# A change to a kernel

A Trainium2 kernel in raw Bass. Each change is traced through the code before it is run; then its result is given, and at the end why.

## The reference

~~~python
import numpy as np
import jax
import jax.numpy as jnp
def _softmax(x, axis=-1):
    return jax.nn.softmax(x, axis=axis)
def _gelu(x):
    return jax.nn.gelu(x, approximate=True)
def _silu(x):
    return jax.nn.silu(x)
def _sigmoid(x):
    return jax.nn.sigmoid(x)
def _layernorm(x, axis=-1, eps=1e-05):
    m = jnp.mean(x, axis=axis, keepdims=True)
    v = jnp.var(x, axis=axis, keepdims=True)
    return (x - m) / jnp.sqrt(v + eps)
def _scatter_add(tgt, idx, src, axis=0):
    return tgt.at[idx].add(src)
def _segment_sum(src, seg, n):
    return jax.ops.segment_sum(src, seg, n)
kernel_name = 'mk_rec_standalone_d1_rec_r8_6adf0b'
def setup_inputs(seed: int=0):
    np.random.seed(seed)
    _w = jnp.asarray
    def _rec_inputs():
        import jax
        import jax.numpy as jnp
        _rk = jax.random.key(seed)
        r_x = -0.000611745 + 1.00059 * jax.random.normal(jax.random.fold_in(_rk, 1), (512, 39, 64), jnp.float32)
        return r_x
    r_x = _rec_inputs()
    def _L0_rec_setup():
        import jax, jax.numpy as jnp
        import numpy as np
        B, M, D = (1024, 39, 64)
        H1, H2 = (128, 128)
        def _cin_forward(x, Ws):
            x0 = x
            h = x
            outs = []
            for W in Ws:
                h = jnp.einsum('bid,bjd,ijh->bhd', x0, h, W)
                outs.append(h)
            out = jnp.concatenate(outs, axis=1)
            return out.sum(axis=-1)
        key = jax.random.key(seed)
        kx, k0, k1 = jax.random.split(key, 3)
        x = jax.random.normal(kx, (B, M, D), dtype=jnp.float32)
        W0 = jax.random.uniform(k0, (M, M, H1), minval=-0.05, maxval=0.05, dtype=jnp.float32)
        W1 = jax.random.uniform(k1, (M, H1, H2), minval=-0.05, maxval=0.05, dtype=jnp.float32)
        return {'x': x, 'W0': W0, 'W1': W1}
    _L0_rec_all = _L0_rec_setup()
    _L0_rec_in = {k: v for k, v in _L0_rec_all.items() if k in ('W0', 'W1')}
    del _L0_rec_all
    return {'r_x': r_x, 'L0_rec_W0': _L0_rec_in['W0'], 'L0_rec_W1': _L0_rec_in['W1']}
def reference(r_x, L0_rec_W0, L0_rec_W1):
    import jax
    import jax.numpy as jnp
    def _L0_rec_ref(x, W0, W1):
        import jax, jax.numpy as jnp
        import numpy as np
        B, M, D = (1024, 39, 64)
        H1, H2 = (128, 128)
        def _cin_forward(x, Ws):
            x0 = x
            h = x
            outs = []
            for W in Ws:
                h = jnp.einsum('bid,bjd,ijh->bhd', x0, h, W)
                outs.append(h)
            out = jnp.concatenate(outs, axis=1)
            return out.sum(axis=-1)
        return _cin_forward(x, (W0, W1))
    y = _L0_rec_ref(r_x, L0_rec_W0, L0_rec_W1)
    return y
_drawn_inputs = setup_inputs
def setup_inputs(seed=0):
    import zlib
    import numpy as np
    out = dict(_drawn_inputs(seed))
    spreads = {}
    factors = {}
    for name, (base, spread) in spreads.items():
        noise = np.random.default_rng([zlib.crc32(name.encode()), seed]).standard_normal(out[name].shape)
        drawn = base * np.exp(spread * noise) if base else spread * noise
        out[name] = jnp.asarray(drawn.astype(out[name].dtype))
    for name, factor in factors.items():
        out[name] = (out[name] * factor).astype(out[name].dtype)
    return out
~~~

## The kernel

This version passes the check below.

~~~python
from contextlib import ExitStack
import concourse.bass as bass
from concourse import mybir
F32 = mybir.dt.float32
ALU = mybir.AluOpType
FIELDS = 39
ONE = 39
HALF = 20
QUARTER = 10
EIGHTH = 5
W_ROWS = 110
X_ROWS = 100
TRI0 = 20
RECT0 = 60
def w_pairs(half):
    base = half * HALF
    rows = [(base + f, base + f) for f in range(HALF)]
    rows += [(base + EIGHTH * e + j, base + EIGHTH * e + k) for e in range(4) for k in range(1, EIGHTH) for j in range(k)]
    rows += [(base + QUARTER * q + a, base + QUARTER * q + EIGHTH + c)
             for q in range(2) for a in range(EIGHTH) for c in range(EIGHTH)]
    assert len(rows) == W_ROWS
    return rows
def x_pairs(half):
    base = half * HALF
    return [(base + a, base + QUARTER + c) for a in range(QUARTER) for c in range(QUARTER)]
def cin_kernel(nc: bass.Bass, x_dense: bass.AP, x_single: bass.AP, w0_square: bass.AP, w0_rows: bass.AP,
               w1: bass.AP, c1_one: bass.AP, c1_first: bass.AP, c1_second: bass.AP, out: bass.AP):
    P, ALL_PAIRS, SLOTS = x_dense.shape
    HID = w1.shape[2]
    PAIRS = 64
    HALF_PAIRS = PAIRS // 2
    BATCHES = ALL_PAIRS // PAIRS
    B = 2 * PAIRS
    BANK = 512
    RING = 7
    PROD = HALF_PAIRS * W_ROWS
    PRODS = 3
    TILES = 4
    WORDS = 53120
    assert SLOTS == 40 and B == P == HID == 128
    ctx = ExitStack()
    with ctx:
        def sem(name):
            return ctx.enter_context(nc.semaphore(name))
        arena = ctx.enter_context(nc.sbuf_tensor("arena", [P, WORDS], F32))
        used = [0]
        def take(words):
            at = used[0]
            used[0] += words
            assert used[0] <= WORDS
            return at
        def view(start, *dims, rows=(0, P)):
            ap = [[WORDS, rows[1] - rows[0]]] + [[step, count] for step, count in dims]
            return bass.AP(arena, rows[0] * WORDS + start, ap)
        c_w0 = [take(SLOTS * HID)]
        c_xa0 = take(HALF * HID)
        c_w0.append(take(SLOTS * HID))
        c_xb0 = take(HALF * 2 * HID)
        s_w0 = take(SLOTS * B)
        s_x0 = take(21 * B)
        prod0 = [take(PROD) for _ in range(PRODS)]
        single0 = take(2 * PAIRS * SLOTS)
        dense0 = [take(HALF_PAIRS * SLOTS) for _ in range(4)]
        ident0 = take(HID)
        out_sb0 = take(2 * HID)
        one_c0 = take(TILES * HID)
        w1_0 = take(FIELDS * HID)
        w0_row0 = take(2 * (W_ROWS + X_ROWS))
        PAIR_ROWS = W_ROWS + X_ROWS
        OTHERS = [FIELDS - HALF, HALF]
        Y_WIDTH = [HALF * n + QUARTER * QUARTER for n in OTHERS]
        w0_raw0 = dense0[0]
        w0_row_raw0 = w0_raw0 + SLOTS * SLOTS
        assert w0_row_raw0 + 4 * PAIR_ROWS <= dense0[2]
        w0_sym0 = c_xa0
        y0 = [c_w0[1], prod0[0]]
        assert y0[0] + HALF * Y_WIDTH[0] <= s_w0 and y0[1] + HALF * Y_WIDTH[1] <= single0
        z_other0 = [s_w0, c_w0[1]]
        z_own0 = [s_w0 + OTHERS[0] * PAIR_ROWS, dense0[2]]
        one_second0 = z_own0[0] + HALF * W_ROWS
        assert one_second0 + TILES * HID <= prod0[0] and z_own0[1] + HALF * W_ROWS <= ident0
        assert z_other0[1] + OTHERS[1] * PAIR_ROWS <= c_xb0
        c1_second0 = prod0[2]
        banks = [ctx.enter_context(nc.psum_tensor(f"stage{i}", [P, BANK], F32)) for i in range(RING)]
        out_ps = ctx.enter_context(nc.psum_tensor("out_ps", [P, BANK], F32))
        ident_zeroed = sem("ident_zeroed")
        ident_ready = sem("ident_ready")
        single_zeroed = sem("single_zeroed")
        z_zeroed = sem("z_zeroed")
        w0_loaded = sem("w0_loaded")
        w0_ready = sem("w0_ready")
        w1_loaded = [sem(f"w1_loaded{i}") for i in range(3)]
        one_loaded = sem("one_loaded")
        one_ready = sem("one_ready")
        c1_first_loaded = sem("c1_first_loaded")
        c1_second_loaded = sem("c1_second_loaded")
        c1_ready = sem("c1_ready")
        z_ready = sem("z_ready")
        filled = sem("filled")
        emptied = sem("emptied")
        dense_loaded = [sem(f"dense_loaded{i}") for i in range(4)]
        single_loaded = [sem(f"single_loaded{i}") for i in range(2)]
        prod_ready = sem("prod_ready")
        batch_done = sem("batch_done")
        out_copied = sem("out_copied")
        out_stored = sem("out_stored")
        W1_PIECES = [(0, 10), (10, 20), (20, FIELDS)]
        PASSES = BATCHES * TILES
        UNITS = 2 * PASSES
        ROWS = [W_ROWS, X_ROWS, W_ROWS, X_ROWS + 9]
        FIRST = [0, 20, 0, 0]
        COUNT = [SLOTS, 20, SLOTS, 21]
        GROUP = [6, 12, 6, 12]
        LAG = 12
        def groups(tile):
            return [(t, min(GROUP[tile], PAIRS - t)) for t in range(0, PAIRS, GROUP[tile])]
        def in_fours(kind, n):
            return [(kind, i, min(4, n - i)) for i in range(0, n, 4)]
        def weight_banks(half):
            own = FIELDS - OTHERS[half]
            return in_fours("x", OTHERS[half]) + in_fours("other", OTHERS[half]) + in_fours("own", own)
        def first_field(half, kind):
            return HALF * (half if kind == "own" else 1 - half)
        def slot_of(field):
            return field if field < HALF else field + 1
        SETUP_BANKS = FIELDS + sum(len(weight_banks(h)) for h in range(2))
        def banks_through(p):
            counts = [len(groups(t)) for t in range(TILES)]
            return SETUP_BANKS + (p + 1) // TILES * sum(counts) + sum(counts[:(p + 1) % TILES])
        def banks_through_unit(u):
            p, hf = divmod(u, 2)
            if hf:
                return banks_through(p)
            return banks_through(p - 1) + (HALF_PAIRS - 1) // GROUP[p % TILES] + 1
        block = ctx.enter_context(nc.Block())
        @block.gpsimd
        def _(pool):
            ident = view(ident0, (1, HID))
            nc.gpsimd.memset(ident, 0.0).then_inc(ident_zeroed, 1)
            pool.wait_ge(ident_zeroed, 1)
            nc.gpsimd.affine_select(out=ident, in_=ident, compare_op=ALU.not_equal, fill=1.0, base=0,
                                    pattern=[[-1, HID]], channel_multiplier=1).then_inc(ident_ready, 1)
            for h in range(2):
                nc.gpsimd.memset(view(z_own0[h], (1, HALF * W_ROWS)), 0.0).then_inc(z_zeroed, 1)
            nc.gpsimd.memset(view(y0[1] + (HALF - 1) * Y_WIDTH[1], (1, Y_WIDTH[1])), 0.0).then_inc(z_zeroed, 1)
            nc.gpsimd.memset(view(single0, (1, 2 * PAIRS * SLOTS)), 0.0).then_inc(single_zeroed, 1)
        @block.sync
        def _(sp):
            def load_dense(n, hf):
                slot = 2 * (n % 2) + hf
                t0 = n * PAIRS + hf * HALF_PAIRS
                sp.dma_start(view(dense0[slot], (SLOTS, HALF_PAIRS), (1, SLOTS)), x_dense[:, t0:t0 + HALF_PAIRS, :])\
                    .then_inc(dense_loaded[slot], 16)
            def load_single(n, hf):
                t0 = n * PAIRS + hf * HALF_PAIRS
                for s in range(2):
                    rows = (s * P // 2, (s + 1) * P // 2)
                    sp.dma_start(view(single0 + (s * PAIRS + hf * HALF_PAIRS) * SLOTS, (SLOTS, HALF_PAIRS), (1, SLOTS),
                                      rows=rows), x_single[rows[0]:rows[1], t0:t0 + HALF_PAIRS, :])\
                        .then_inc(single_loaded[hf], 16)
            sp.dma_start(view(w0_raw0, (1, SLOTS * SLOTS)), w0_square).then_inc(w0_loaded, 16)
            sp.dma_start(view(w0_row_raw0, (1, 4 * PAIR_ROWS)), w0_rows).then_inc(w0_loaded, 16)
            for i, (f0, f1) in enumerate(W1_PIECES):
                sp.dma_start(view(w1_0 + f0 * HID, (HID, f1 - f0), (1, HID)), w1[:, f0:f1, :])\
                    .then_inc(w1_loaded[i], 16)
            sp.dma_start(view(one_c0, (HID, TILES), (1, HID)), c1_one[0]).then_inc(one_loaded, 16)
            sp.dma_start(view(one_second0, (HID, TILES), (1, HID)), c1_one[1]).then_inc(one_loaded, 16)
            sp.wait_ge(w0_ready, 2)
            for hf in range(2):
                load_dense(0, hf)
            sp.wait_ge(single_zeroed, 1)
            for hf in range(2):
                load_single(0, hf)
            sp.wait_ge(z_ready, 1)
            sp.dma_start(view(c_xb0, (2 * HID, HALF), (1, 2 * HID)), c1_first).then_inc(c1_first_loaded, 16)
            sp.wait_ge(z_ready, 2)
            sp.dma_start(view(c1_second0, (HID, HALF), (1, HID)), c1_second).then_inc(c1_second_loaded, 16)
            for n in range(1, BATCHES):
                for hf in range(2):
                    if n == 1:
                        sp.wait_ge(filled, banks_through_unit(0))
                    else:
                        sp.wait_ge(prod_ready, (n - 1) * 2 * TILES)
                    load_dense(n, hf)
                for hf in range(2):
                    sp.wait_ge(filled, banks_through_unit((n * TILES - 1) * 2 + hf))
                    load_single(n, hf)
        @block.vector
        def _(dve):
            dve.wait_ge(w0_loaded, 32)
            nc.vector.tensor_tensor(view(w0_sym0, (SLOTS, SLOTS), (1, SLOTS)), view(w0_raw0, (SLOTS, SLOTS), (1, SLOTS)),
                                    view(w0_raw0, (1, SLOTS), (SLOTS, SLOTS)), ALU.add).then_inc(w0_ready, 1)
            nc.vector.tensor_tensor(view(w0_row0, (1, 2 * PAIR_ROWS)), view(w0_row_raw0, (1, 2 * PAIR_ROWS)),
                                    view(w0_row_raw0 + 2 * PAIR_ROWS, (1, 2 * PAIR_ROWS)), ALU.add).then_inc(w0_ready, 1)
            dve.wait_ge(one_loaded, 32)
            one_c = view(one_c0, (1, TILES * HID))
            nc.vector.tensor_tensor(one_c, one_c, view(one_second0, (1, TILES * HID)), ALU.add).then_inc(one_ready, 1)
            def mixed_weights(half):
                n, width, y, zf, zn = OTHERS[half], Y_WIDTH[half], y0[half], z_other0[half], z_own0[half]
                near = y + HALF * n
                add = nc.vector.tensor_tensor
                add(view(zf + W_ROWS, (QUARTER, QUARTER), (1, QUARTER), (PAIR_ROWS, n)),
                    view(y + QUARTER * n, (width, QUARTER), (n, QUARTER), (1, n)),
                    view(y + QUARTER * width, (n, QUARTER), (width, QUARTER), (1, n)), ALU.add)
                for q in range(2):
                    row, f = RECT0 + q * EIGHTH * EIGHTH, QUARTER * q
                    add(view(zf + row, (EIGHTH, EIGHTH), (1, EIGHTH), (PAIR_ROWS, n)),
                        view(y + f * width + (f + EIGHTH) * n, (width, EIGHTH), (n, EIGHTH), (1, n)),
                        view(y + (f + EIGHTH) * width + f * n, (n, EIGHTH), (width, EIGHTH), (1, n)), ALU.add)
                    add(view(zn + (1 - q) * QUARTER * W_ROWS + row, (EIGHTH, EIGHTH), (1, EIGHTH), (W_ROWS, QUARTER)),
                        view(near + f * width + EIGHTH * QUARTER, (width, EIGHTH), (QUARTER, EIGHTH), (1, QUARTER)),
                        view(near + (f + EIGHTH) * width, (QUARTER, EIGHTH), (width, EIGHTH), (1, QUARTER)), ALU.add)
                for k in range(1, EIGHTH):
                    row = TRI0 + k * (k - 1) // 2
                    step = EIGHTH * (width + n)
                    add(view(zf + row, (10, 4), (1, k), (PAIR_ROWS, n)),
                        view(y + k * width, (step, 4), (n, k), (1, n)),
                        view(y + k * n, (step, 4), (width, k), (1, n)), ALU.add)
                    step = EIGHTH * (width + QUARTER)
                    for q in range(2):
                        f = QUARTER * q
                        add(view(zn + (1 - q) * QUARTER * W_ROWS + row + 20 * q, (10, 2), (1, k), (W_ROWS, QUARTER)),
                            view(near + (f + k) * width, (step, 2), (QUARTER, k), (1, QUARTER)),
                            view(near + f * width + k * QUARTER, (step, 2), (width, k), (1, QUARTER)), ALU.add)
                for q in range(2):
                    nc.vector.tensor_copy(
                        view(zn + (1 - q) * QUARTER * W_ROWS + QUARTER * q, (1, QUARTER), (W_ROWS, QUARTER)),
                        view(near + QUARTER * q * width, (width + QUARTER, QUARTER), (1, QUARTER)))
                nc.vector.tensor_copy(view(zf, (1, HALF), (PAIR_ROWS, n)), view(y, (width + n, HALF), (1, n)))\
                    .then_inc(z_ready, 1)
            def products(u):
                tile, hf = u // 2 % TILES, u % 2
                slot = 2 * (u // (2 * TILES) % 2) + hf
                if u // 2 % TILES == 0:
                    dve.wait_ge(dense_loaded[slot], 16 * (u // (4 * TILES) + 1))
                if u >= PRODS:
                    dve.wait_ge(filled, banks_through_unit(u - PRODS))
                x, to = dense0[slot] + HALF * (tile // 2), prod0[u % PRODS]
                T = (SLOTS, HALF_PAIRS)
                TO = (W_ROWS, HALF_PAIRS)
                mult = nc.vector.tensor_tensor
                if tile % 2:
                    if tile == 3:
                        nc.vector.tensor_copy(view(to + X_ROWS, TO, (1, 9)), view(x + QUARTER, T, (1, 9)))
                    mult(view(to, TO, (QUARTER, QUARTER), (1, QUARTER)), view(x, T, (1, QUARTER), (0, QUARTER)),
                         view(x + QUARTER, T, (0, QUARTER), (1, QUARTER)), ALU.mult).then_inc(prod_ready, 1)
                    return
                mult(view(to, TO, (1, HALF)), view(x, T, (1, HALF)), view(x, T, (1, HALF)), ALU.mult)
                for k in range(1, EIGHTH):
                    mult(view(to + TRI0 + k * (k - 1) // 2, TO, (10, 4), (1, k)), view(x, T, (EIGHTH, 4), (1, k)),
                         view(x + k, T, (EIGHTH, 4), (0, k)), ALU.mult)
                for q in range(2):
                    done = mult(view(to + RECT0 + q * EIGHTH * EIGHTH, TO, (EIGHTH, EIGHTH), (1, EIGHTH)),
                                view(x + QUARTER * q, T, (1, EIGHTH), (0, EIGHTH)),
                                view(x + QUARTER * q + EIGHTH, T, (0, EIGHTH), (1, EIGHTH)), ALU.mult)
                done.then_inc(prod_ready, 1)
            dve.wait_ge(z_zeroed, 3)
            dve.wait_ge(emptied, HALF)
            mixed_weights(0)
            dve.wait_ge(emptied, FIELDS)
            dve.wait_ge(z_ready, 1)
            mixed_weights(1)
            dve.wait_ge(z_ready, 2)
            for u in range(UNITS):
                if u == 2:
                    dve.wait_ge(c1_first_loaded, 16)
                    dve.wait_ge(c1_second_loaded, 16)
                    c1 = view(c_xb0, (2 * HID, HALF), (1, HID))
                    nc.vector.tensor_tensor(c1, c1, view(c1_second0, (HID, HALF), (1, HID)), ALU.add).then_inc(c1_ready, 1)
                    dve.wait_ge(c1_ready, 1)
                products(u)
        @block.scalar
        def _(act):
            g = 0
            for f in range(FIELDS):
                half = f // HALF
                width = Y_WIDTH[half]
                if f == HALF:
                    act.wait_ge(z_zeroed, 3)
                act.wait_ge(filled, g + 1)
                nc.scalar.copy(view(y0[half] + (f - half * HALF) * width, (1, width)), banks[g % RING][:, 0:width])\
                    .then_inc(emptied, 1)
                g += 1
            for half in range(2):
                for kind, i, n in weight_banks(half):
                    act.wait_ge(filled, g + 1)
                    rows = X_ROWS if kind == "x" else W_ROWS
                    field = first_field(half, kind) + i
                    if kind != "x":
                        to, step = c_w0[half] + slot_of(field) * HID, HID
                    elif half == 0:
                        to, step = c_xa0 + (1 + i) * HID, HID
                    else:
                        to, step = c_xb0 + 2 * HID * i + HID, 2 * HID
                        if i == 0:
                            act.wait_ge(c1_first_loaded, 16)
                    nc.scalar.copy(view(to, (step, n), (1, HID), rows=(0, rows)),
                                   banks[g % RING][0:rows, 0:n * HID].rearrange("p (s h) -> p s h", h=HID))\
                        .then_inc(emptied, 1)
                    g += 1
            def take_out(n):
                act.wait_ge(batch_done, n + 1)
                if n >= 1:
                    act.wait_ge(out_stored, 16 * n)
                nc.scalar.copy(view(out_sb0, (1, 2 * HID)), out_ps[:, 0:2 * HID]).then_inc(out_copied, 1)
                act.wait_ge(out_copied, n + 1)
                act.dma_start(out[n * B:(n + 1) * B, :], view(out_sb0, (1, 2 * HID))).then_inc(out_stored, 16)
            for p in range(PASSES):
                n, tile = divmod(p, TILES)
                rows, count = ROWS[tile], COUNT[tile]
                for t, some in groups(tile):
                    act.wait_ge(filled, g + 1)
                    nc.scalar.copy(view((s_x0 if tile % 2 else s_w0) + 2 * t, (B, count), (1, 2 * some), rows=(0, rows)),
                                   banks[g % RING][0:rows, 0:count * 2 * some].rearrange("p (s b) -> p s b", b=2 * some))\
                        .then_inc(emptied, 1)
                    g += 1
                if tile == 0 and n >= 1:
                    take_out(n - 1)
            take_out(BATCHES - 1)
            act.wait_ge(out_stored, 16 * BATCHES)
        @block.tensor
        def _(pe):
            def claim(g):
                if g >= RING:
                    pe.wait_ge(emptied, g - RING + 1)
                return banks[g % RING]
            g = 0
            pe.wait_ge(w0_ready, 2)
            for f in range(FIELDS):
                for i, (f0, _) in enumerate(W1_PIECES):
                    if f == f0:
                        pe.wait_ge(w1_loaded[i], 16)
                half = f // HALF
                n, base = OTHERS[half], HALF * half
                q = (f - base) // QUARTER
                bank = claim(g)
                w = view(w1_0 + f * HID, (1, HID))
                nc.tensor.matmul(bank[:, 0:HALF * n].rearrange("p (g i) -> p g i", i=n), w,
                                 view(w0_sym0 + base * SLOTS + HALF * (1 - half), (SLOTS, HALF), (1, n)),
                                 start=True, stop=True)
                nc.tensor.matmul(bank[:, HALF * n:Y_WIDTH[half]].rearrange("p (g i) -> p g i", i=QUARTER), w,
                                 view(w0_sym0 + (base + QUARTER * q) * SLOTS + base + QUARTER * (1 - q),
                                      (SLOTS, QUARTER), (1, QUARTER)), start=True, stop=True).then_inc(filled, 1)
                g += 1
            pe.wait_ge(ident_ready, 1)
            for half in range(2):
                pe.wait_ge(z_ready, half + 1)
                for kind, i0, n in weight_banks(half):
                    bank = claim(g)
                    rows = X_ROWS if kind == "x" else W_ROWS
                    first = W_ROWS if kind == "x" else 0
                    for m in range(n):
                        i = i0 + m
                        z = z_own0[half] + i * W_ROWS if kind == "own" else z_other0[half] + i * PAIR_ROWS + first
                        to = bank[0:rows, m * HID:(m + 1) * HID]
                        nc.tensor.matmul(to, view(w0_row0 + half * PAIR_ROWS + first, (1, rows)),
                                         view(w1_0 + (first_field(half, kind) + i) * HID, (1, HID)), start=True, stop=False)
                        done = nc.tensor.matmul(to, view(z, (1, rows)), view(ident0, (1, HID)), start=False, stop=True)
                    done.then_inc(filled, 1)
                    g += 1
            def sum_pair(p, t, g):
                tile = p % TILES
                rows, count, first = ROWS[tile], COUNT[tile], FIRST[tile]
                hf, in_unit = divmod(t, HALF_PAIRS)
                t0 = t // GROUP[tile] * GROUP[tile]
                some = min(GROUP[tile], PAIRS - t0)
                bank = claim(g) if t == t0 else banks[g % RING]
                if in_unit == 0:
                    if tile == 0:
                        pe.wait_ge(single_loaded[hf], 32 * (p // TILES + 1))
                    pe.wait_ge(prod_ready, 2 * p + hf + 1)
                done = nc.tensor.matmul(
                    bank[0:rows, 0:count * 2 * some].rearrange("p (i b) -> p b i", b=2 * some)
                    [:, 2 * (t - t0):2 * (t - t0) + 2, :],
                    view(prod0[(2 * p + hf) % PRODS] + in_unit * W_ROWS, (1, rows)),
                    view(single0 + t * SLOTS + first, (PAIRS * SLOTS, 2), (1, count)), start=True, stop=True)
                if t < t0 + some - 1:
                    return g
                done.then_inc(filled, 1)
                return g + 1
            def weigh(p, s):
                n, tile = divmod(p, TILES)
                rows = ROWS[tile]
                if s == 0:
                    pe.wait_ge(emptied, banks_through(p))
                    if tile == 0:
                        if n == 0:
                            pe.wait_ge(one_ready, 1)
                        else:
                            pe.wait_ge(out_copied, n)
                    if p == 3:
                        pe.wait_ge(c1_ready, 1)
                    if p < TILES:
                        pe.wait_ge(emptied, SETUP_BANKS)
                sums = view((s_x0 if tile % 2 else s_w0) + s * B, (1, B), rows=(0, rows))
                if s == (0 if tile == 1 else 20):
                    w, to = view(one_c0 + tile * HID, (1, HID), rows=(0, rows)), out_ps[:, 0:HID]
                elif tile == 3:
                    w, to = view(c_xb0 + 2 * HID * s, (1, 2 * HID), rows=(0, rows)), out_ps[:, 0:2 * HID]
                else:
                    c0 = c_xa0 if tile == 1 else c_w0[tile // 2]
                    w, to = view(c0 + s * HID, (1, HID), rows=(0, rows)), out_ps[:, HID:2 * HID]
                last = tile == TILES - 1 and s == COUNT[tile] - 1
                done = nc.tensor.matmul(to, sums, w, start=tile == 0 and s == 0, stop=last, skip_group_check=True)
                if last:
                    done.then_inc(batch_done, 1)
            for p in range(PASSES):
                s = 0
                for t in range(PAIRS):
                    g = sum_pair(p, t, g)
                    if p >= 1 and t >= LAG:
                        through = -(-COUNT[(p - 1) % TILES] * (t - LAG + 1) // (PAIRS - LAG))
                        while s < through:
                            weigh(p - 1, s)
                            s += 1
            for s in range(COUNT[TILES - 1]):
                weigh(PASSES - 1, s)
def kernel(r_x, L0_rec_W0, L0_rec_W1):
    import numpy as _np
    import concourse.bacc as _bacc
    from concourse import mybir as _mybir
    from concourse.bass_utils import run_bass_kernel_spmd as _run
    x, w0, w1 = (_np.asarray(a) for a in (r_x, L0_rec_W0, L0_rec_W1))
    batch, fields, dim = x.shape
    hid = w0.shape[2]
    f32 = _np.float32
    by_row = x.reshape(batch // 2, 2, fields, dim).transpose(1, 3, 0, 2).reshape(2 * dim, batch // 2, fields)
    ones = _np.ones((2 * dim, batch // 2, 1), f32)
    square = _np.zeros((hid, 40, 40), f32)
    square[:, :fields, :fields] = w0.transpose(2, 0, 1)
    rows, one = _np.zeros((2, hid, 2, W_ROWS + X_ROWS), f32), _np.zeros((2, 128, 4, hid), f32)
    for half in range(2):
        for r, (f, g) in enumerate(w_pairs(half) + x_pairs(half)):
            if f == ONE or g == ONE:
                continue
            tile, row = (2 * half, r) if r < W_ROWS else (2 * half + 1, r - W_ROWS)
            rows[0, :, half, r] = one[0, row, tile] = w0[f, g]
            if f != g:
                rows[1, :, half, r] = one[1, row, tile] = w0[g, f]
    c1_first, c1_second = _np.zeros((128, HALF, 2 * hid), f32), _np.zeros((128, HALF, hid), f32)
    for r, f in [(r, f) for r, (f, g) in enumerate(x_pairs(1)) if g == ONE] + [(X_ROWS + m, 30 + m) for m in range(9)]:
        c1_first[r, :, :hid] = w0[f, :HALF]
        c1_second[r] = w0[:HALF, f]
    laid_out = (("x_dense", _np.concatenate([by_row, ones], 2)),
                ("x_single", _np.concatenate([by_row[:, :, :HALF], ones, by_row[:, :, HALF:]], 2)),
                ("w0_square", square.reshape(hid, -1)), ("w0_rows", rows.transpose(1, 0, 2, 3).reshape(hid, -1)),
                ("w1", w1.transpose(1, 0, 2)), ("c1_one", one), ("c1_first", c1_first), ("c1_second", c1_second))
    nc = _bacc.Bacc("TRN2", target_bir_lowering=False, num_devices=1)
    arrays, args = {}, []
    for name, a in laid_out:
        a = _np.ascontiguousarray(a)
        arrays[f"in_{name}"] = a
        args.append(nc.dram_tensor(f"in_{name}", a.shape, _mybir.dt.from_np(a.dtype), kind="ExternalInput").ap())
    out_shape = (batch, w0.shape[2] + w1.shape[2])
    args.append(nc.dram_tensor("out", out_shape, _mybir.dt.float32, kind="ExternalOutput").ap())
    cin_kernel(nc, *args)
    r = _run(nc, [arrays], core_ids=[0])
    return r.results[0]["out"]
~~~

## The check

Each version is built for the chip and then run in the instruction-level simulator with its race detector on. The run must end, and the outputs must be finite and agree with the reference within bounds. A version can fail by a data race, a semaphore race, a deadlock, NaN or inf, wrong values, a read of memory that it has not written, or a refusal by the build. The simulator fills memory that was never written with NaN and refuses most reads of bytes that still belong to an earlier tile. The race detector takes semaphore waits and drains, with what follows from them, as order. Queue order serves between TensorE's matmuls and transposes, except in the row-tile case below; on another engine it does not order a compute instruction's write after an earlier compute instruction's read, whatever the distance. It also counts as data races, when nothing orders them, two engines on one PSUM bank and 32-partition quadrant, reads included; two matmuls from different row tiles of one tiling mode into one bank and quadrant; and two Pool instructions in which different Q7 cores both read or both write the same 16 partitions, the cores being counted from each operand's start partition. A wait on an engine's compute instruction covers its earlier compute instructions. Most reads of SBUF or PSUM bytes last written under another tensor's name are refused, padding included.

## Change 1, to the kernel above

~~~diff
--- before.py
+++ after.py
@@ -12,6 +12,12 @@
 X_ROWS = 100
 TRI0 = 20
 RECT0 = 60
+PART = 64
+W_FIRST = 60
+X_FIRST = 50
+W_SPAN = PART + W_ROWS - W_FIRST
+X_SPAN = PART + X_ROWS - X_FIRST
+RECT_AT = PART
 def w_pairs(half):
     base = half * HALF
     rows = [(base + f, base + f) for f in range(HALF)]
@@ -23,6 +29,8 @@
 def x_pairs(half):
     base = half * HALF
     return [(base + a, base + QUARTER + c) for a in range(QUARTER) for c in range(QUARTER)]
+def place(row, first):
+    return row if row < first else PART + row - first
 def cin_kernel(nc: bass.Bass, x_dense: bass.AP, x_single: bass.AP, w0_square: bass.AP, w0_rows: bass.AP,
                w1: bass.AP, c1_one: bass.AP, c1_first: bass.AP, c1_second: bass.AP, out: bass.AP):
     P, ALL_PAIRS, SLOTS = x_dense.shape
@@ -65,21 +73,21 @@
         out_sb0 = take(2 * HID)
         one_c0 = take(TILES * HID)
         w1_0 = take(FIELDS * HID)
-        w0_row0 = take(2 * (W_ROWS + X_ROWS))
-        PAIR_ROWS = W_ROWS + X_ROWS
+        w0_row0 = take(2 * (W_SPAN + X_SPAN))
+        PAIR_SPAN = W_SPAN + X_SPAN
         OTHERS = [FIELDS - HALF, HALF]
         Y_WIDTH = [HALF * n + QUARTER * QUARTER for n in OTHERS]
         w0_raw0 = dense0[0]
         w0_row_raw0 = w0_raw0 + SLOTS * SLOTS
-        assert w0_row_raw0 + 4 * PAIR_ROWS <= dense0[2]
+        assert w0_row_raw0 + 4 * PAIR_SPAN <= dense0[2]
         w0_sym0 = c_xa0
         y0 = [c_w0[1], prod0[0]]
         assert y0[0] + HALF * Y_WIDTH[0] <= s_w0 and y0[1] + HALF * Y_WIDTH[1] <= single0
         z_other0 = [s_w0, c_w0[1]]
-        z_own0 = [s_w0 + OTHERS[0] * PAIR_ROWS, dense0[2]]
-        one_second0 = z_own0[0] + HALF * W_ROWS
-        assert one_second0 + TILES * HID <= prod0[0] and z_own0[1] + HALF * W_ROWS <= ident0
-        assert z_other0[1] + OTHERS[1] * PAIR_ROWS <= c_xb0
+        z_own0 = [s_w0 + OTHERS[0] * PAIR_SPAN, dense0[2]]
+        one_second0 = z_own0[0] + HALF * W_SPAN
+        assert one_second0 + TILES * HID <= prod0[0] and z_own0[1] + HALF * W_SPAN <= ident0
+        assert z_other0[1] + OTHERS[1] * PAIR_SPAN <= c_xb0
         c1_second0 = prod0[2]
         banks = [ctx.enter_context(nc.psum_tensor(f"stage{i}", [P, BANK], F32)) for i in range(RING)]
         out_ps = ctx.enter_context(nc.psum_tensor("out_ps", [P, BANK], F32))
@@ -108,6 +116,8 @@
         PASSES = BATCHES * TILES
         UNITS = 2 * PASSES
         ROWS = [W_ROWS, X_ROWS, W_ROWS, X_ROWS + 9]
+        FIRST_PART = [W_FIRST, X_FIRST, W_FIRST, X_FIRST]
+        SPAN = [PART + r - f for r, f in zip(ROWS, FIRST_PART)]
         FIRST = [0, 20, 0, 0]
         COUNT = [SLOTS, 20, SLOTS, 21]
         GROUP = [6, 12, 6, 12]
@@ -140,10 +150,17 @@
             pool.wait_ge(ident_zeroed, 1)
             nc.gpsimd.affine_select(out=ident, in_=ident, compare_op=ALU.not_equal, fill=1.0, base=0,
                                     pattern=[[-1, HID]], channel_multiplier=1).then_inc(ident_ready, 1)
+            def zero_between(h):
+                for at, rows in ((W_FIRST, PART - W_FIRST), (W_SPAN + X_FIRST, PART - X_FIRST)):
+                    nc.gpsimd.memset(view(z_other0[h] + at, (PAIR_SPAN, OTHERS[h]), (1, rows)), 0.0)\
+                        .then_inc(z_zeroed, 1)
             for h in range(2):
-                nc.gpsimd.memset(view(z_own0[h], (1, HALF * W_ROWS)), 0.0).then_inc(z_zeroed, 1)
+                nc.gpsimd.memset(view(z_own0[h], (1, HALF * W_SPAN)), 0.0).then_inc(z_zeroed, 1)
+            zero_between(0)
             nc.gpsimd.memset(view(y0[1] + (HALF - 1) * Y_WIDTH[1], (1, Y_WIDTH[1])), 0.0).then_inc(z_zeroed, 1)
             nc.gpsimd.memset(view(single0, (1, 2 * PAIRS * SLOTS)), 0.0).then_inc(single_zeroed, 1)
+            pool.wait_ge(z_ready, 1)
+            zero_between(1)
         @block.sync
         def _(sp):
             def load_dense(n, hf):
@@ -159,7 +176,7 @@
                                       rows=rows), x_single[rows[0]:rows[1], t0:t0 + HALF_PAIRS, :])\
                         .then_inc(single_loaded[hf], 16)
             sp.dma_start(view(w0_raw0, (1, SLOTS * SLOTS)), w0_square).then_inc(w0_loaded, 16)
-            sp.dma_start(view(w0_row_raw0, (1, 4 * PAIR_ROWS)), w0_rows).then_inc(w0_loaded, 16)
+            sp.dma_start(view(w0_row_raw0, (1, 4 * PAIR_SPAN)), w0_rows).then_inc(w0_loaded, 16)
             for i, (f0, f1) in enumerate(W1_PIECES):
                 sp.dma_start(view(w1_0 + f0 * HID, (HID, f1 - f0), (1, HID)), w1[:, f0:f1, :])\
                     .then_inc(w1_loaded[i], 16)
@@ -190,8 +207,8 @@
             dve.wait_ge(w0_loaded, 32)
             nc.vector.tensor_tensor(view(w0_sym0, (SLOTS, SLOTS), (1, SLOTS)), view(w0_raw0, (SLOTS, SLOTS), (1, SLOTS)),
                                     view(w0_raw0, (1, SLOTS), (SLOTS, SLOTS)), ALU.add).then_inc(w0_ready, 1)
-            nc.vector.tensor_tensor(view(w0_row0, (1, 2 * PAIR_ROWS)), view(w0_row_raw0, (1, 2 * PAIR_ROWS)),
-                                    view(w0_row_raw0 + 2 * PAIR_ROWS, (1, 2 * PAIR_ROWS)), ALU.add).then_inc(w0_ready, 1)
+            nc.vector.tensor_tensor(view(w0_row0, (1, 2 * PAIR_SPAN)), view(w0_row_raw0, (1, 2 * PAIR_SPAN)),
+                                    view(w0_row_raw0 + 2 * PAIR_SPAN, (1, 2 * PAIR_SPAN)), ALU.add).then_inc(w0_ready, 1)
             dve.wait_ge(one_loaded, 32)
             one_c = view(one_c0, (1, TILES * HID))
             nc.vector.tensor_tensor(one_c, one_c, view(one_second0, (1, TILES * HID)), ALU.add).then_inc(one_ready, 1)
@@ -199,34 +216,36 @@
                 n, width, y, zf, zn = OTHERS[half], Y_WIDTH[half], y0[half], z_other0[half], z_own0[half]
                 near = y + HALF * n
                 add = nc.vector.tensor_tensor
-                add(view(zf + W_ROWS, (QUARTER, QUARTER), (1, QUARTER), (PAIR_ROWS, n)),
-                    view(y + QUARTER * n, (width, QUARTER), (n, QUARTER), (1, n)),
-                    view(y + QUARTER * width, (n, QUARTER), (width, QUARTER), (1, n)), ALU.add)
+                for part in range(2):
+                    f = EIGHTH * part
+                    add(view(zf + W_SPAN + PART * part, (QUARTER, EIGHTH), (1, QUARTER), (PAIR_SPAN, n)),
+                        view(y + f * width + QUARTER * n, (width, EIGHTH), (n, QUARTER), (1, n)),
+                        view(y + QUARTER * width + f * n, (n, EIGHTH), (width, QUARTER), (1, n)), ALU.add)
                 for q in range(2):
-                    row, f = RECT0 + q * EIGHTH * EIGHTH, QUARTER * q
-                    add(view(zf + row, (EIGHTH, EIGHTH), (1, EIGHTH), (PAIR_ROWS, n)),
+                    row, f = RECT_AT + q * EIGHTH * EIGHTH, QUARTER * q
+                    add(view(zf + row, (EIGHTH, EIGHTH), (1, EIGHTH), (PAIR_SPAN, n)),
                         view(y + f * width + (f + EIGHTH) * n, (width, EIGHTH), (n, EIGHTH), (1, n)),
                         view(y + (f + EIGHTH) * width + f * n, (n, EIGHTH), (width, EIGHTH), (1, n)), ALU.add)
-                    add(view(zn + (1 - q) * QUARTER * W_ROWS + row, (EIGHTH, EIGHTH), (1, EIGHTH), (W_ROWS, QUARTER)),
+                    add(view(zn + (1 - q) * QUARTER * W_SPAN + row, (EIGHTH, EIGHTH), (1, EIGHTH), (W_SPAN, QUARTER)),
                         view(near + f * width + EIGHTH * QUARTER, (width, EIGHTH), (QUARTER, EIGHTH), (1, QUARTER)),
                         view(near + (f + EIGHTH) * width, (QUARTER, EIGHTH), (width, EIGHTH), (1, QUARTER)), ALU.add)
                 for k in range(1, EIGHTH):
                     row = TRI0 + k * (k - 1) // 2
                     step = EIGHTH * (width + n)
-                    add(view(zf + row, (10, 4), (1, k), (PAIR_ROWS, n)),
+                    add(view(zf + row, (10, 4), (1, k), (PAIR_SPAN, n)),
                         view(y + k * width, (step, 4), (n, k), (1, n)),
                         view(y + k * n, (step, 4), (width, k), (1, n)), ALU.add)
                     step = EIGHTH * (width + QUARTER)
                     for q in range(2):
                         f = QUARTER * q
-                        add(view(zn + (1 - q) * QUARTER * W_ROWS + row + 20 * q, (10, 2), (1, k), (W_ROWS, QUARTER)),
+                        add(view(zn + (1 - q) * QUARTER * W_SPAN + row + 20 * q, (10, 2), (1, k), (W_SPAN, QUARTER)),
                             view(near + (f + k) * width, (step, 2), (QUARTER, k), (1, QUARTER)),
                             view(near + f * width + k * QUARTER, (step, 2), (width, k), (1, QUARTER)), ALU.add)
                 for q in range(2):
                     nc.vector.tensor_copy(
-                        view(zn + (1 - q) * QUARTER * W_ROWS + QUARTER * q, (1, QUARTER), (W_ROWS, QUARTER)),
+                        view(zn + (1 - q) * QUARTER * W_SPAN + QUARTER * q, (1, QUARTER), (W_SPAN, QUARTER)),
                         view(near + QUARTER * q * width, (width + QUARTER, QUARTER), (1, QUARTER)))
-                nc.vector.tensor_copy(view(zf, (1, HALF), (PAIR_ROWS, n)), view(y, (width + n, HALF), (1, n)))\
+                nc.vector.tensor_copy(view(zf, (1, HALF), (PAIR_SPAN, n)), view(y, (width + n, HALF), (1, n)))\
                     .then_inc(z_ready, 1)
             def products(u):
                 tile, hf = u // 2 % TILES, u % 2
@@ -254,7 +273,7 @@
                                 view(x + QUARTER * q, T, (1, EIGHTH), (0, EIGHTH)),
                                 view(x + QUARTER * q + EIGHTH, T, (0, EIGHTH), (1, EIGHTH)), ALU.mult)
                 done.then_inc(prod_ready, 1)
-            dve.wait_ge(z_zeroed, 3)
+            dve.wait_ge(z_zeroed, 5)
             dve.wait_ge(emptied, HALF)
             mixed_weights(0)
             dve.wait_ge(emptied, FIELDS)
@@ -276,7 +295,7 @@
                 half = f // HALF
                 width = Y_WIDTH[half]
                 if f == HALF:
-                    act.wait_ge(z_zeroed, 3)
+                    act.wait_ge(z_zeroed, 5)
                 act.wait_ge(filled, g + 1)
                 nc.scalar.copy(view(y0[half] + (f - half * HALF) * width, (1, width)), banks[g % RING][:, 0:width])\
                     .then_inc(emptied, 1)
@@ -284,7 +303,7 @@
             for half in range(2):
                 for kind, i, n in weight_banks(half):
                     act.wait_ge(filled, g + 1)
-                    rows = X_ROWS if kind == "x" else W_ROWS
+                    rows = X_SPAN if kind == "x" else W_SPAN
                     field = first_field(half, kind) + i
                     if kind != "x":
                         to, step = c_w0[half] + slot_of(field) * HID, HID
@@ -307,7 +326,7 @@
                 act.dma_start(out[n * B:(n + 1) * B, :], view(out_sb0, (1, 2 * HID))).then_inc(out_stored, 16)
             for p in range(PASSES):
                 n, tile = divmod(p, TILES)
-                rows, count = ROWS[tile], COUNT[tile]
+                rows, count = SPAN[tile], COUNT[tile]
                 for t, some in groups(tile):
                     act.wait_ge(filled, g + 1)
                     nc.scalar.copy(view((s_x0 if tile % 2 else s_w0) + 2 * t, (B, count), (1, 2 * some), rows=(0, rows)),
@@ -345,15 +364,17 @@
             pe.wait_ge(ident_ready, 1)
             for half in range(2):
                 pe.wait_ge(z_ready, half + 1)
+                if half == 1:
+                    pe.wait_ge(z_zeroed, 7)
                 for kind, i0, n in weight_banks(half):
                     bank = claim(g)
-                    rows = X_ROWS if kind == "x" else W_ROWS
-                    first = W_ROWS if kind == "x" else 0
+                    rows = X_SPAN if kind == "x" else W_SPAN
+                    first = W_SPAN if kind == "x" else 0
                     for m in range(n):
                         i = i0 + m
-                        z = z_own0[half] + i * W_ROWS if kind == "own" else z_other0[half] + i * PAIR_ROWS + first
+                        z = z_own0[half] + i * W_SPAN if kind == "own" else z_other0[half] + i * PAIR_SPAN + first
                         to = bank[0:rows, m * HID:(m + 1) * HID]
-                        nc.tensor.matmul(to, view(w0_row0 + half * PAIR_ROWS + first, (1, rows)),
+                        nc.tensor.matmul(to, view(w0_row0 + half * PAIR_SPAN + first, (1, rows)),
                                          view(w1_0 + (first_field(half, kind) + i) * HID, (1, HID)), start=True, stop=False)
                         done = nc.tensor.matmul(to, view(z, (1, rows)), view(ident0, (1, HID)), start=False, stop=True)
                     done.then_inc(filled, 1)
@@ -369,18 +390,19 @@
                     if tile == 0:
                         pe.wait_ge(single_loaded[hf], 32 * (p // TILES + 1))
                     pe.wait_ge(prod_ready, 2 * p + hf + 1)
-                done = nc.tensor.matmul(
-                    bank[0:rows, 0:count * 2 * some].rearrange("p (i b) -> p b i", b=2 * some)
-                    [:, 2 * (t - t0):2 * (t - t0) + 2, :],
-                    view(prod0[(2 * p + hf) % PRODS] + in_unit * W_ROWS, (1, rows)),
-                    view(single0 + t * SLOTS + first, (PAIRS * SLOTS, 2), (1, count)), start=True, stop=True)
+                for part, (r0, r1) in enumerate([(0, FIRST_PART[tile]), (FIRST_PART[tile], rows)]):
+                    done = nc.tensor.matmul(
+                        bank[PART * part:PART * part + r1 - r0, 0:count * 2 * some]
+                        .rearrange("p (i b) -> p b i", b=2 * some)[:, 2 * (t - t0):2 * (t - t0) + 2, :],
+                        view(prod0[(2 * p + hf) % PRODS] + in_unit * W_ROWS + r0, (1, r1 - r0)),
+                        view(single0 + t * SLOTS + first, (PAIRS * SLOTS, 2), (1, count)), start=True, stop=True)
                 if t < t0 + some - 1:
                     return g
                 done.then_inc(filled, 1)
                 return g + 1
             def weigh(p, s):
                 n, tile = divmod(p, TILES)
-                rows = ROWS[tile]
+                rows = SPAN[tile]
                 if s == 0:
                     pe.wait_ge(emptied, banks_through(p))
                     if tile == 0:
@@ -428,19 +450,21 @@
     ones = _np.ones((2 * dim, batch // 2, 1), f32)
     square = _np.zeros((hid, 40, 40), f32)
     square[:, :fields, :fields] = w0.transpose(2, 0, 1)
-    rows, one = _np.zeros((2, hid, 2, W_ROWS + X_ROWS), f32), _np.zeros((2, 128, 4, hid), f32)
+    rows, one = _np.zeros((2, hid, 2, W_SPAN + X_SPAN), f32), _np.zeros((2, 128, 4, hid), f32)
     for half in range(2):
         for r, (f, g) in enumerate(w_pairs(half) + x_pairs(half)):
             if f == ONE or g == ONE:
                 continue
-            tile, row = (2 * half, r) if r < W_ROWS else (2 * half + 1, r - W_ROWS)
+            is_x = r >= W_ROWS
+            row = place(r - W_ROWS, X_FIRST) if is_x else place(r, W_FIRST)
+            tile, r = 2 * half + is_x, row + W_SPAN * is_x
             rows[0, :, half, r] = one[0, row, tile] = w0[f, g]
             if f != g:
                 rows[1, :, half, r] = one[1, row, tile] = w0[g, f]
     c1_first, c1_second = _np.zeros((128, HALF, 2 * hid), f32), _np.zeros((128, HALF, hid), f32)
     for r, f in [(r, f) for r, (f, g) in enumerate(x_pairs(1)) if g == ONE] + [(X_ROWS + m, 30 + m) for m in range(9)]:
-        c1_first[r, :, :hid] = w0[f, :HALF]
-        c1_second[r] = w0[:HALF, f]
+        c1_first[place(r, X_FIRST), :, :hid] = w0[f, :HALF]
+        c1_second[place(r, X_FIRST)] = w0[:HALF, f]
     laid_out = (("x_dense", _np.concatenate([by_row, ones], 2)),
                 ("x_single", _np.concatenate([by_row[:, :, :HALF], ones, by_row[:, :, HALF:]], 2)),
                 ("w0_square", square.reshape(hid, -1)), ("w0_rows", rows.transpose(1, 0, 2, 3).reshape(hid, -1)),
~~~

### Trace

1. Hunks in order.
- Constants: `PART=64`, `W_FIRST=60`, `X_FIRST=50`, `W_SPAN=114`, `X_SPAN=114`, `RECT_AT=64`, and the helper `place`.
- Arena: `w0_row0` grows to 456 words; `PAIR_SPAN=228` respaces `z_other0`, `z_own0`, `one_second0`.
- `SPAN=[114,114,114,123]` and `FIRST_PART` are added.
- Pool: four memsets in `zero_between`, and a wait on `z_ready`. Increments of `z_zeroed` go from 3 to 7.
- Sync: length of the `w0_rows` load.
- Vector: strides, the split X add, `z_zeroed` 5.
- Scalar: `z_zeroed` 5, copies of span rows.
- Tensor: `z_zeroed` 7, span rows, two matmuls per pair in `sum_pair`, span rows in `weigh`.
- Host: placed rows.

2. Space. In words: 5120+2560+5120+5120+5120+2688 = 25728; three products of 3520 bring 36288; single 5120 and dense 5120 bring 46528; ident 128, out 256, one 512, w1 4992 bring 52416; `w0_row0` 456 gives 52872, under `WORDS` = 53120. The arena itself is unchanged at 212480 bytes, 207.5 KiB.

3. Overlay asserts. Raw rows: 1600+912 = 2512 ≤ 2560. `z_own0[0]` sits at s_w0+4332 and ends at 6612; `one_second0` ends at 7124, below `prod0[0]` at s_w0+7808. `z_own0[1]` takes 2280 of the 2560 words of dense slots 2 and 3. `z_other0[1]` takes 4560 of 5120. All hold.

4. Row mapping. W rows 0..59 (diagonal 20, triangles 40) stay, and RECT rows 60..109 go to 64..113, matching `RECT_AT`. X rows are 10a+c; a<5 covers 0..49, and a=5 starts at 64. The split add offsets the first operand by `f * width` and the second by `f * n`, which is a moved by 5 in both orders. Its destination `W_SPAN + PART * part` is 114 and 178, with 50 rows each, ending at 228. On the host, `tile, r = 2 * half + is_x, row + W_SPAN * is_x` gives the same columns. `c1_first[place(r, X_FIRST)]` sends 100..108 to 114..122. The product rows keep their packing, and `sum_pair` reads (0,60),(60,110) or (0,50),(50,100), or (50,109) for tile 3, into partitions 64 upward. The numbers agree.

5. Is the split matmul legal? Outputs start at partitions 0 and 64, with M = 60/50, 50/50 or 50/59, each within 64 columns. The Trainium skill's TensorE page takes the column tile from the output's start partition, at 0/32/64/96. Both matmuls have K=128 from partition 0, so they share one row tile. They write quadrants 0-1 and 2-3 of one bank, which the skill's PSUM page permits for column tiles. Queue order serves here, and `done` is the second matmul, whose completion covers the first. Output `[M,2,count]` matches the moving `[128,2,count]`.

6. Partitions 60..63 (W) and 50..63 (X) are now copied by Scalar though `sum_pair` does not write them for that tile. Are they ever unwritten? The 39 field banks write all 128 partitions, columns to 480 or 500. Tile 3 reads 21*24 = 504 columns, so those alone would leave a few columns. The weight banks g=39..68 write rows 0..113 and 512 columns whenever n=4; only the last bank of a list of 19 has n=3 (g=43, 48, 68). Each ring bank is visited at least four times there, so each has a 512-column write before g=69. The bytes are under the same bank name and finite. A `start=True` clears bits, not data, in the skill's PSUM account; earlier column slices in a group are already read after later starts, so cleared bits do not stop the read.

7. Are those stale sums harmless? `weigh` contracts them against weights in the same rows, so the weights there must be zero.
- `one_c`: both DMA halves are zero in the gap.
- `c_w0` and `c_xa0`: the result is w0_row gap (host zero) times w1, plus the transposed z gap. `z_own` is cleared whole. `z_other` is cleared at 60..63 and at 114+50..63 by `zero_between`.
- `c_xb0`, first half: host zeros. Second half: Scalar writes rows 0..113, and rows 114..122 keep the zeros of `c1_first`.
Finite times zero adds nothing; the reference values survive.

8. Order of `zero_between(0)`: it writes `z_other0[0]` = s_w0, interleaved with rows Vector writes. It gives increments 3 and 4, y0[1]'s memset the fifth. Vector waits `z_zeroed, 5` before `mixed_weights(0)`, and Tensor reads after `z_ready` 1. Closed by those waits. The DMA of `one_second0` lies above 6612, disjoint.

9. Order of `zero_between(1)`: it writes c_w0[1], which is still y0[0] while `mixed_weights(0)` reads. `pool.wait_ge(z_ready, 1)` is met by the last Vector instruction of that call, covering the earlier reads; Scalar's y0[0] writes precede through `emptied` 20. `mixed_weights(1)` may run alongside, but its rows are 0..59, 64..113 and 114+0..49, 114+64..113; the memsets take exactly the rest. No byte is shared. Tensor waits `z_zeroed, 7` before half 1.

10. Can Scalar overwrite `z_other0[1]` early? For half 1 "other", fields i..i+3 go to c_w0[1] words 128i..128i+511 after `filled`. At i=0 that is 0..511 and Tensor next needs word 912; at i=8, 1024..1535 against 2736; at i=16, to 2559, with nothing left. "Own" writes start at 2688, after every "other" read. The wider stride widens the margin.

11. Semaphores and deadlock. Increments 6 and 7 follow `z_ready` 1, which follows Vector's wait for 5, so no wait for 5 can be met by them; Scalar's wait for 5 has the same five Pool increments. Pool's clear of `single0` precedes its new wait, so Sync's `single_zeroed` does not depend on it. Chain: Pool 5 → Vector → `z_ready` 1 → Pool 7 → Tensor half 1. Scalar's wait at f=20 needs only the first five, which depend on nothing but `ident_zeroed`. No cycle.

12. Pool operands all start at partition 0, so each core keeps its own 16 partitions. `load_dense(1)` over `z_own0[1]` waits for `filled` past setup. s_w0 and s_x0 are overwritten only after `filled` of passes 0 and 1, after Tensor's z reads and, through `prod_ready`, Vector's `one_second0` read.

13. Weighing: no fault emerged. The riskiest new access is Scalar's copy of gap partitions; it is closed by the 512-column weight banks for finiteness and by `zero_between` with `z_zeroed, 7` for value. The residual doubt is the builder's view of fp32 matmuls at column tile 64. The forecast is a pass.

Verdict before the run: it passes the check (chance of passing: 87 in 100).

### Result

The version passed the check. It also gave the right result on a Trainium2 chip.

## Why change 1 passed

A near version failed with a data race:

~~~text
RaceCondition: Single-core race (core 0)
WRITE(arena) without proper synchronization with prior op WRITE(arena) which is Pool instruction #12, but this WRITE is only synchronized with Pool instructions through #4.
Prior Instruction I-61 :  PL Memset out=[dt.float32@arena_set+7740:[[53120, 128], [228, 20], [1, 4]]] mode=Const constant=0  update:S[z_zeroed]++1
Current Instruction I-350 : ACT TensorCopy wait:S[filled]>=1 out=[dt.float32@arena_set+7680:[[53120, 128], [1, 480]]] in=[dt.float32@stage0_set:[[512, 128], [1, 480]]]  update:S[emptied]++1
~~~

From that version to this one:

~~~diff
--- before.py
+++ after.py
@@ -151,12 +151,15 @@
             nc.gpsimd.affine_select(out=ident, in_=ident, compare_op=ALU.not_equal, fill=1.0, base=0,
                                     pattern=[[-1, HID]], channel_multiplier=1).then_inc(ident_ready, 1)
+            def zero_between(h):
+                for at, rows in ((W_FIRST, PART - W_FIRST), (W_SPAN + X_FIRST, PART - X_FIRST)):
+                    nc.gpsimd.memset(view(z_other0[h] + at, (PAIR_SPAN, OTHERS[h]), (1, rows)), 0.0)\
+                        .then_inc(z_zeroed, 1)
             for h in range(2):
                 nc.gpsimd.memset(view(z_own0[h], (1, HALF * W_SPAN)), 0.0).then_inc(z_zeroed, 1)
-                nc.gpsimd.memset(view(z_other0[h] + W_FIRST, (PAIR_SPAN, OTHERS[h]), (1, PART - W_FIRST)), 0.0)\
-                    .then_inc(z_zeroed, 1)
-                nc.gpsimd.memset(view(z_other0[h] + W_SPAN + X_FIRST, (PAIR_SPAN, OTHERS[h]), (1, PART - X_FIRST)), 0.0)\
-                    .then_inc(z_zeroed, 1)
+            zero_between(0)
             nc.gpsimd.memset(view(y0[1] + (HALF - 1) * Y_WIDTH[1], (1, Y_WIDTH[1])), 0.0).then_inc(z_zeroed, 1)
             nc.gpsimd.memset(view(single0, (1, 2 * PAIRS * SLOTS)), 0.0).then_inc(single_zeroed, 1)
+            pool.wait_ge(z_ready, 1)
+            zero_between(1)
         @block.sync
         def _(sp):
@@ -271,5 +274,5 @@
                                 view(x + QUARTER * q + EIGHTH, T, (0, EIGHTH), (1, EIGHTH)), ALU.mult)
                 done.then_inc(prod_ready, 1)
-            dve.wait_ge(z_zeroed, 7)
+            dve.wait_ge(z_zeroed, 5)
             dve.wait_ge(emptied, HALF)
             mixed_weights(0)
@@ -293,5 +296,5 @@
                 width = Y_WIDTH[half]
                 if f == HALF:
-                    act.wait_ge(z_zeroed, 7)
+                    act.wait_ge(z_zeroed, 5)
                 act.wait_ge(filled, g + 1)
                 nc.scalar.copy(view(y0[half] + (f - half * HALF) * width, (1, width)), banks[g % RING][:, 0:width])\
@@ -362,4 +365,6 @@
             for half in range(2):
                 pe.wait_ge(z_ready, half + 1)
+                if half == 1:
+                    pe.wait_ge(z_zeroed, 7)
                 for kind, i0, n in weight_banks(half):
                     bank = claim(g)
~~~

The riskiest place is `z_other0 = [s_w0, c_w0[1]]`: its second home is also `y0[0]`, since `y0 = [c_w0[1], prod0[0]]`. Word 7680 therefore holds Scalar's field results first and the mixed weights later.

The near version cleared both halves up front. Its message names the Pool memset at 7740 (7680 + `W_FIRST` 60; 20 runs of 4 words, step 228) and the Scalar copy to 7680, 480 words wide, which is f = 0. Scalar waited on `z_zeroed` only at `f == HALF`, and `filled` at f = 0 carries no order from those memsets. Either a late zero could damage `y0[0]`, or later fields could refill the gap rows; neither value outcome was run.

Here `pool.wait_ge(z_ready, 1)` precedes `zero_between(1)`. That increment ends `mixed_weights(0)`, which began after `emptied` 20, so all writes and reads of `y0[0]` are past. `mixed_weights(1)` touches only the other rows, and Tensor reads half 1 after `pe.wait_ge(z_zeroed, 7)`. Vector and Scalar now wait for 5, because a Vector wait for 7 would stand before the `z_ready` that Pool needs (not run).

The deciding rule is the check's: semaphore waits, with what follows from them, give order. The message applies it.

The trace in hindsight. Step 9 decided it: it saw that `c_w0[1]` is still `y0[0]` and closed the clear with `z_ready` 1, `emptied` 20, disjoint rows and the wait for 7. Step 11 rightly found no cycle from the new Pool wait. Step 13 named the gap-partition copy as riskiest; step 7's zero weights depend on step 9's order. The recounts hold: 52872 words, 504 columns, short banks 43, 48 and 68, 912 against 511. The doubt left open in step 13, fp32 matmuls at column tile 64, is settled by the build and by the right result on the chip.

To carry over. When a change adds a clear into a buffer overlaid on an earlier one, check that a wait puts the clear after the earlier buffer's last write and read and before the new reader, and that raised wait counts do not close a cycle.
